# A change to a kernel

A Trainium2 kernel in raw Bass. Each change is traced through the code before it is run; then its result is given, and at the end why.

## The inputs

From the reference program:

~~~python
kernel_name = 'mk_xattn_ffn_d1_seqx_r8_46d296'
~~~

The reference program's inputs, by name, type and shape:

~~~text
x: float32 [4, 256, 128]
ctx_1024: float32 [4, 1601, 128]
L0_xattn_Wq: float32 [128, 128]
L0_xattn_bq: float32 [128]
L0_xattn_Wk: float32 [128, 128]
L0_xattn_bk: float32 [128]
L0_xattn_Wv: float32 [128, 128]
L0_xattn_bv: float32 [128]
L0_ffn_router_weight: float32 [8, 128]
L0_ffn_router_bias: float32 [8]
L0_ffn_gate_up_proj: float32 [8, 128, 512]
L0_ffn_gate_up_bias: float32 [8, 512]
L0_ffn_down_proj: float32 [8, 256, 128]
L0_ffn_down_bias: float32 [8, 128]
~~~

## The kernel

This version passes the check below. Parts that the changes do not touch are left out, as marked.

~~~python
import numpy as np
import concourse.bass as bass
from concourse import mybir
from contextlib import ExitStack
F32 = mybir.dt.float32
F32R = mybir.dt.float32r
ALU = mybir.AluOpType
ACT = mybir.ActivationFunctionType
AX = mybir.AxisListType
BATCHES, QUERIES, DIM = 4, 256, 128
KEYS = 1601
EXPERTS, HIDDEN, TOP_K = 8, 256, 2
P = 128
TILES = BATCHES * QUERIES // P
TPB = QUERIES // P
KT_FULL = KEYS // P
KT = KT_FULL + 1
K_REST = KEYS - KT_FULL * P
KEYS_EVEN = KEYS + KEYS % 2
SCALE = float(1.0 / np.sqrt(DIM).astype(np.float32))
CLIP = 100.0
EPS = 1e-5
ALPHA, LIMIT = 1.702, 7.0
E_BASE = float(np.float32(np.e))
_CW = KEYS // 4 // 2 * 2
# ... lines 26 to 34 stand in the diff
HTOK = HALF * P
# ... lines 36 to 53 stand in the diff
            return es.enter_context(nc.sbuf_tensor(name, shape, dt))
        def sem(name):
            return es.enter_context(nc.semaphore(name))
# ... lines 57 to 68 stand in the diff
        db_sb = sb("db_sb", [EXPERTS, DIM])
        ident = sb("ident", [P, P])
        before = sb("before", [P, EXPERTS, EXPERTS])
        minus_half = sb("minus_half", [P, TILES])
        e_base = sb("e_base", [P, TPB * EXPERTS])
        stats = sb("stats", [P, TILES, 6])
        mv = sb("mv", [P, TILES, 2])
        ve = sb("ve", [P, TILES])
        rstd = sb("rstd", [P, TILES])
        neg_mean = sb("neg_mean", [P, TILES])
        shift = sb("shift", [P, TILES])
        xn = sb("xn", [P, TILES, DIM])
        stats2 = sb("stats2", [P, TILES, 6])
        mv2 = sb("mv2", [P, TILES, 2])
        ve2 = sb("ve2", [P, TILES])
# ... lines 84 to 90 stand in the diff
        row_max = sb("row_max", [P, TILES, NCH + 1])
        neg_max = sb("neg_max", [P, TILES])
        row_sum = sb("row_sum", [P, TILES])
# ... lines 94 to 99 stand in the diff
        oT = sb("oT", [P, TPB * P])
        xb = sb("xb", [P, TILES, DIM])
        x1 = sb("x1", [P, TILES, DIM])
# ... lines 103 to 114 left out
        rank = sb("rank", [P, TILES, EXPERTS])
        w_route = sb("w_route", [P, TILES, EXPERTS])
        w_scaled = sb("w_scaled", [P, TILES * EXPERTS])
# ... lines 118 to 126 stand in the diff
        T = [es.enter_context(nc.psum_tensor(f"T{i}", [P, 512], F32)) for i in range(2)]
# ... lines 128 to 137 stand in the diff
        blank_ready = sem("blank_ready")
        var_ready, rstd_ready, xn_ready = sem("var_ready"), sem("rstd_ready"), sem("xn_ready")
# ... lines 140 to 149 stand in the diff
        xb_ready, inv_ready = sem("xb_ready"), sem("inv_ready")
        x2_done, x2_hi_ready, x2_lo_ready = sem("x2_done"), sem("x2_hi_ready"), sem("x2_lo_ready")
        r_done, logit_ready, ldiff_ready, exp_ready = sem("r_done"), sem("logit_ready"), sem("ldiff_ready"), sem("exp_ready")
        lmax_ready, esum_ready, esum_inv_ready = sem("lmax_ready"), sem("esum_ready"), sem("esum_inv_ready")
        prob_ready, beats_ready, route_ready = sem("prob_ready"), sem("beats_ready"), sem("route_ready")
        chain = sem("chain")
        w_ready = sem("w_ready")
        w_hi_ready = sem("w_hi_ready")
        gub1_ready = sem("gub1_ready")
        gu_done, gate_copied, up_copied = sem("gu_done"), sem("gate_copied"), sem("up_copied")
        silu_ready, up_clipped, act_ready = sem("silu_ready"), sem("up_clipped"), sem("act_ready")
        y_done, y_scaled, y_added = sem("y_done"), sem("y_scaled"), sem("y_added")
        bias_added, y_tile_added, y_tile_done = sem("bias_added"), sem("y_tile_added"), sem("y_tile_done")
        wT_done, wT_copied, db_done = sem("wT_done"), sem("wT_copied"), sem("db_done")
        first_half_ready, out_ready = sem("first_half_ready"), sem("out_ready")
        block = es.enter_context(nc.Block())
        x_v = x.rearrange("b (t p) d -> p (b t) d", p=P)
        out_v = out.rearrange("b (t p) d -> p (b t) d", p=P)
# ... lines 168 to 186 stand in the diff
            sp.wait_ge(first_half_ready, 1)
            sp.dma_start(out_v[:, 0:HALF], out_sb[:, 0:HALF]).then_inc(out_done, 16)
            for t in range(HALF, TILES, 2):
                sp.wait_ge(out_ready, t - HALF + 2)
                sp.dma_start(out_v[:, t:t + 2], out_sb[:, t:t + 2]).then_inc(out_done, 16)
            sp.wait_ge(out_done, 48)
        @block.gpsimd
        def _(pool):
            nc.gpsimd.memset(ident[:], 0.0).then_inc(const_ready, 1)
            nc.gpsimd.memset(minus_half[:], -0.5).then_inc(const_ready, 1)
            pool.wait_ge(const_ready, 2)
            nc.gpsimd.affine_select(out=ident[:], in_=ident[:], compare_op=ALU.not_equal, fill=1.0, base=0,
                                    pattern=[[-1, P]], channel_multiplier=1).then_inc(const_ready, 1)
            def inverse_root(dst, src, n, ready, k, then):
                pool.wait_ge(ready, k)
                nc.gpsimd.tensor_tensor(dst, src, minus_half[:, 0:n], ALU.pow).then_inc(then, 1)
            inverse_root(rstd[:, 0:TPB], ve[:, 0:TPB], TPB, var_ready, 1, rstd_ready)
            for j in range(1, len(PREP)):
                t0, n = PREP[j]
                inverse_root(rstd[:, t0:t0 + n], ve[:, t0:t0 + n], n, var_ready, j + 1, rstd_ready)
                pool.wait_ge(rstd_ready, j + 1)
                nc.gpsimd.tensor_tensor(shift[:, t0:t0 + n], neg_mean[:, t0:t0 + n], rstd[:, t0:t0 + n],
                                        ALU.mult).then_inc(shift_ready, 1)
# ... lines 210 to 214 left out
            pool.wait_ge(rows_in, 16)
            nc.gpsimd.tensor_tensor(xb[:], x_sb[:], bv_sb.unsqueeze(1).to_broadcast([P, TILES, DIM]),
                                    ALU.add).then_inc(xb_ready, 1)
            def router_exponentials(b):
                s = slice(b * TPB, (b + 1) * TPB)
# ... lines 220 to 226 stand in the diff
                router_exponentials(b)
            def add_expert(step, k):
                _, h = PAIR_STEPS[k]
# ... lines 230 to 233 left out
                nc.gpsimd.tensor_tensor(acc, acc, y_sb[:, k % 2, :], ALU.add).then_inc(y_added, 1)
# ... lines 235 to 242 left out
            nc.gpsimd.tensor_tensor(out_sb[:, 0:HALF, :].rearrange("p t d -> p (t d)"),
                                    x1[:, 0:HALF, :].rearrange("p t d -> p (t d)"), y_sb[:, 1, :],
                                    ALU.add).then_inc(first_half_ready, 1)
# ... lines 246 to 259 stand in the diff
                for t in range(t0, t0 + n):
                    ins = nc.scalar.activation(xn[:, t, :], x_sb[:, t, :], ACT.Identity, bias=shift[:, t:t + 1],
                                               scale=rstd[:, t:t + 1])
                ins.then_inc(xn_ready, 1)
            def copy_xT(j):
                t0, n = PREP[j]
                act.wait_ge(xT_done, j + 1)
                nc.scalar.activation(xT[:, t0 * P:(t0 + n) * P], M[:, 0:n * P], ACT.Copy).then_inc(xT_copied, 1)
# ... lines 268 to 280 stand in the diff
                act.wait_ge(negmax_ready, n + 1)
                nc.scalar.activation(pr[:, b % 2, q, 0:KEYS], sc[:, q, 0:KEYS], ACT.Exp, bias=neg_max[:, n:n + 1],
# ... lines 283 to 289 stand in the diff
                                     ACT.Copy).then_inc(t_free[bank], 1)
            def copy_oT(b):
                act.wait_ge(o_done, b + 1)
                nc.scalar.activation(oT[:], O[:, 0:TPB * P], ACT.Copy).then_inc(oT_copied, 1)
# ... lines 294 to 341 stand in the diff
            def ups(step, k, col, ih):
                act.wait_ge(gu_done, step * 4 + 2 * ih + 2)
                if not isinstance(step, int) or step >= 2:
                    act.wait_ge(act_ready, step * 2 - 2)
                nc.scalar.activation(up[:, k % 2, ih, :], S[2 * ih + 1][:], ACT.Identity,
                                     bias=gub1_sb[:, bass.ds(col + 2 + ih, 1)]).then_inc(up_copied, 1)
            def silus(step, k, ih):
                act.wait_ge(gate_copied, step * 2 + ih + 1)
                nc.scalar.activation(gate[:, k % 2, ih, :], gate[:, k % 2, ih, :], ACT.Silu,
                                     scale=ALPHA).then_inc(silu_ready, 1)
# ... lines 352 to 355 left out
            def split_w_hi(step, k, e):
                act.wait_ge(gu_done, step * 4 + 4)
                nc.scalar.activation(w_hi[k % 2][:], gu_sb[:, bass.ds(e * (2 * HIDDEN), 2 * HIDDEN)],
                                     ACT.Copy).then_inc(w_hi_ready, 1)
            def copy_wT(h):
                act.wait_ge(wT_done, h + 1)
                nc.scalar.activation(wT[:, h * HTOK:(h + 1) * HTOK], BIAS[h][0:EXPERTS, :], ACT.Copy).then_inc(wT_copied, 1)
            def scale_y(step, k, e):
                _, h = PAIR_STEPS[k]
# ... lines 365 to 367 left out
                for t in range(HALF):
                    n = h * HALF + t
                    ins = nc.scalar.activation(y_sb[:, k % 2, t * DIM:(t + 1) * DIM], T[k % 2][:, t * DIM:(t + 1) * DIM],
                                               ACT.Copy, scale=w_scaled[:, bass.ds(e * TILES + n, 1)])
# ... lines 372 to 418 left out
        def _(dve):
# ... lines 420 to 424 left out
            def moments(src, st, m, v, t0, n, then, negated=None):
                for t in range(t0, t0 + n):
                    ins = nc.vector.bn_stats(st[:, t, :], src[:, t, :])
                link(ins)
                for t in range(t0, t0 + n):
                    ins = nc.vector.bn_aggr(m[:, t, :], st[:, t, :])
                link(ins)
                if negated is not None:
                    nc.vector.tensor_scalar(negated[:, t0:t0 + n], m[:, t0:t0 + n, 0], -1.0, None, ALU.mult)
                nc.vector.tensor_scalar(v[:, t0:t0 + n], m[:, t0:t0 + n, 1], EPS, None, ALU.add).then_inc(then, 1)
            def normalise(dst, src, m, r, t0, n, ready, k, then):
                dve.wait_ge(ready, k)
                for t in range(t0, t0 + n):
                    ins = nc.vector.tensor_scalar(dst[:, t, :], src[:, t, :], m[:, t, 0:1], r[:, t:t + 1],
                                                  ALU.subtract, ALU.mult)
                ins.then_inc(then, 1)
            def split_g(j):
# ... lines 442 to 459 stand in the diff
                    dve.wait_ge(g_lo_ready, prep_of(n) + 1)
                    if b >= 1:
                        dve.wait_ge(p_ready, n - TPB + 1)
                for c in chunks:
                    c0, w, _ = SCORE_CHUNKS[c]
                    dve.wait_ge(s_done, n * NCH + c + 1)
                    nc.vector.tensor_scalar(sc[:, q, c0:c0 + w], S[c][:, 0:w], clip_hi[:, n:n + 1], None, ALU.min, ALU.max,
                                            accum_out=row_max[:, n, c:c + 1]).then_inc(s_free, 1)
            def finish_scores(b, q, between=None):
                n = b * TPB + q
                dve.wait_ge(s_free, (n + 1) * NCH)
                nc.vector.tensor_reduce(neg_max[:, n:n + 1], row_max[:, n, :], AX.X, ALU.max, negate=True).then_inc(negmax_ready, 1)
                if between:
                    between()
                nc.vector.tensor_scalar(sc[:, q, 0:KEYS], sc[:, q, 0:KEYS], row_max[:, n, NCH:NCH + 1], None,
                                        ALU.max).then_inc(clipped, 1)
            def invert_sums(b):
                s = slice(b * TPB, (b + 1) * TPB)
                dve.wait_ge(p_ready, (b + 1) * TPB)
                nc.vector.reciprocal(inv_sum[:, s], row_sum[:, s]).then_inc(inv_ready, 1)
            def residual(b):
# ... lines 481 to 483 left out
                for q in range(TPB):
                    n = b * TPB + q
                    ins = nc.vector.scalar_tensor_tensor(x1[:, n, :], O[:, q * DIM:(q + 1) * DIM], inv_sum[:, n:n + 1],
                                                         xb[:, n, :], ALU.mult, ALU.add)
# ... lines 488 to 498 left out
            def residual_variance(b):
                s = slice(b * TPB, (b + 1) * TPB)
                dve.wait_ge(mv2_ready, b + 1)
                nc.vector.tensor_scalar(ve2[:, s], mv2[:, s, 1], EPS, None, ALU.add).then_inc(var2_ready, 1)
# ... lines 503 to 506 left out
            def split_x2(b):
                s = slice(b * QUERIES, (b + 1) * QUERIES)
                dve.wait_ge(x2_hi_ready, b + 1)
                nc.vector.tensor_tensor(x2_lo[:, s], M[:, 0:QUERIES], x2_hi[:, s].bitcast(F32),
                                        ALU.subtract).then_inc(x2_lo_ready, 1)
            def add_router_bias(b):
                s = slice(b * TPB, (b + 1) * TPB)
                dve.wait_ge(r_done, b + 1)
                dve.wait_ge(rows_in, 16)
                nc.vector.tensor_tensor(logit[:, s, :], M[:, 0:TPB * EXPERTS].rearrange("p (t e) -> p t e", e=EXPERTS),
                                        rb_sb.unsqueeze(1).to_broadcast([P, TPB, EXPERTS]), ALU.add).then_inc(logit_ready, 1)
# ... lines 518 to 521 left out
            def logit_differences(b):
                s = slice(b * TPB, (b + 1) * TPB)
                dve.wait_ge(lmax_ready, b + 1)
                nc.vector.tensor_tensor(logit[:, s, :], logit[:, s, :],
                                        lmax[:, s].unsqueeze(2).to_broadcast([P, TPB, EXPERTS]),
                                        ALU.subtract).then_inc(ldiff_ready, 1)
            def half(h):
                return slice(h * HALF, (h + 1) * HALF)
            def sum_exponentials(h):
                s = half(h)
                dve.wait_ge(exp_ready, 1 + 2 * h)
                nc.vector.tensor_reduce(esum[:, s], ex[:, s, :], AX.X, ALU.add).then_inc(esum_ready, 1)
# ... lines 534 to 537 left out
            def route_probabilities(h):
                s = half(h)
                dve.wait_ge(esum_inv_ready, h + 1)
                nc.vector.tensor_tensor(prob[:, s, :], ex[:, s, :], esum_inv[:, s].unsqueeze(2).to_broadcast([P, HALF, EXPERTS]),
                                        ALU.mult).then_inc(prob_ready, 1)
            def route_compare(h):
# ... lines 544 to 547 left out
                other, own = prob[:, s, :].unsqueeze(2).to_broadcast(cube), prob[:, s, :].unsqueeze(3).to_broadcast(cube)
# ... lines 549 to 552 left out
                link(nc.vector.tensor_tensor(t4, t4, before[:].unsqueeze(1).to_broadcast(cube), ALU.mult))
                nc.vector.tensor_tensor(beats[:], beats[:], ties[:], ALU.add).then_inc(beats_ready, 1)
            def route_weights(h):
                s = half(h)
                dve.wait_ge(beats_ready, h + 1)
                link(nc.vector.tensor_reduce(rank[:, s, :], beats[:].rearrange("p (t e) j -> p t e j", e=EXPERTS), AX.X, ALU.add))
                link(nc.vector.scalar_tensor_tensor(w_route[:, s, :], rank[:, s, :], float(TOP_K), prob[:, s, :],
                                                    ALU.is_lt, ALU.mult))
                nc.vector.tensor_scalar(w_scaled[:].rearrange("p (e t) -> p t e", t=TILES)[:, s, :], w_route[:, s, :],
                                        1.0 / ALPHA, None, ALU.mult).then_inc(route_ready, 1)
            def split_w_hi(e, buf):
                nc.vector.tensor_copy(w_hi[buf][:], gu_sb[:, bass.ds(e * (2 * HIDDEN), 2 * HIDDEN)]).then_inc(w_hi_ready, 1)
            def split_w_lo(e, buf):
                dve.wait_ge(w_hi_ready, e + 1)
                nc.vector.tensor_tensor(w_lo[buf][:], gu_sb[:, bass.ds(e * (2 * HIDDEN), 2 * HIDDEN)],
# ... lines 568 to 605 stand in the diff
                    clip_scores(b, 0, range(chunks_before))
                    residual(b - 2)
                    clip_scores(b, 0, range(chunks_before, 3))
# ... lines 609 to 612 left out
                    normalise(xn2, x1, mv2, rstd2, (b - 2) * TPB, TPB, rstd2_ready, b - 1, xn2_ready)
                else:
                    clip_scores(b, 0)
                    finish_scores(b, 0)
                    dve.wait_ge(more_in, 16)
# ... lines 618 to 631 stand in the diff
                if b == 1:
                    dve.wait_ge(gu_in, 16)
                    for e in range(2):
# ... lines 635 to 639 left out
            last = BATCHES - 1
            def gates(step, k, col, ih):
                dve.wait_ge(gu_done, step * 4 + 2 * ih + 1)
                nc.vector.tensor_scalar(gate[:, k % 2, ih, :], S[2 * ih][:], gub_sb[:, bass.ds(col + ih, 1)], LIMIT,
                                        ALU.add, ALU.min).then_inc(gate_copied, 1)
            def clip_ups(step, k, ih):
                dve.wait_ge(up_copied, step * 2 + ih + 1)
                nc.vector.tensor_scalar(up[:, k % 2, ih, :], up[:, k % 2, ih, :], 1.0 + LIMIT, 1.0 - LIMIT,
                                        ALU.min, ALU.max).then_inc(up_clipped, 1)
            def products(step, k, halves=range(2)):
                for ih in halves:
# ... lines 651 to 654 left out
                    nc.vector.tensor_tensor(act_t[k % 2][:, ih, :], up[:, k % 2, ih, :], gate[:, k % 2, ih, :],
                                            ALU.mult).then_inc(act_ready, 1)
# ... lines 657 to 724 left out
            def add_bias(h):
                dve.wait_ge(db_done, h + 1)
                dve.wait_ge(y_added, STEPS - 3)
                s = slice(h * HALF, (h + 1) * HALF)
                nc.vector.tensor_tensor(x1[:, s, :], BIAS[h][:].rearrange("p (t d) -> p t d", d=DIM), x1[:, s, :],
                                        ALU.add).then_inc(bias_added, 1)
# ... lines 731 to 741 left out
            for t in range(HALF):
                n = HALF + t
                w = (EXPERTS - 2) * TILES + n
                nc.vector.scalar_tensor_tensor(x1[:, n, :], T[0][:, t * DIM:(t + 1) * DIM], w_scaled[:, w:w + 1],
                                               x1[:, n, :], ALU.mult, ALU.add).then_inc(y_tile_added, 1)
            for t in range(HALF):
# ... lines 748 to 751 left out
                nc.vector.scalar_tensor_tensor(out_sb[:, n, :], S[t][:, 0:DIM], w_scaled[:, w:w + 1],
                                               x1[:, n, :], ALU.mult, ALU.add).then_inc(out_ready, 1)
        @block.tensor
        def _(pe):
# ... lines 756 to 758 left out
                return nc.tensor.matmul(dst, a_lo, b_hi, start=False, stop=True)
            def transpose_xn(j):
# ... lines 761 to 820 stand in the diff
                        at = ((t - t0) * TPB + q) * P
                        ins = nc.tensor.transpose(T[bank][0:rows, at:at + P], pr[:, b % 2, q, t * P:t * P + rows], ident[:])
# ... lines 823 to 830 stand in the diff
                    rows = P if t < KT_FULL else K_REST
                    ins = nc.tensor.matmul(O[:, 0:TPB * P], ctx_sb[b][0:rows, t, :], pT[0:rows, t, :],
                                           start=(t == 0), stop=(t == KT - 1))
                if t == KT - 1:
                    ins.then_inc(o_done, 1)
            def project_v(b):
                pe.wait_ge(more_in, 16)
                pe.wait_ge(oT_copied, b + 1)
                for q in range(TPB):
                    ins = nc.tensor.matmul(O[:, q * DIM:(q + 1) * DIM], oT[:, q * P:(q + 1) * P], wv_sb, start=True, stop=True)
                ins.then_inc(v_done, 1)
            def transpose_x2(b):
# ... lines 843 to 845 left out
                for q in range(TPB):
                    ins = nc.tensor.transpose(M[:, q * P:(q + 1) * P], xn2[:, b * TPB + q, :], ident[:])
                ins.then_inc(x2_done, 1)
            def router(b):
                pe.wait_ge(x2_lo_ready, b + 1)
                for q in range(TPB):
                    tok = slice((b * TPB + q) * P, (b * TPB + q + 1) * P)
                    ins = three(M[:, q * EXPERTS:(q + 1) * EXPERTS], x2_hi[:, tok], x2_lo[:, tok], wr_hi[:], wr_lo[:])
# ... lines 854 to 867 stand in the diff
                        transpose_p(b, g + 1)
                    weighted_sum(b, g)
                    if part == 0 and g < 2:
# ... lines 871 to 887 stand in the diff
                scores(b, 0, [2])
                if b == BATCHES - 1:
                    project_v(b - 2)
                if b >= 2:
# ... lines 892 to 913 stand in the diff
            last = BATCHES - 1
            def gate_up(step, k, ih, loads):
                _, h = PAIR_STEPS[k]
                tok = slice(h * HTOK, (h + 1) * HTOK)
# ... lines 918 to 920 left out
                for part in range(2):
                    if isinstance(step, int) and step == 0:
                        if ih == 0 and part == 0:
                            pe.wait_ge(s_free, TILES * NCH)
                    else:
                        pe.wait_ge(up_copied if part else gate_copied, step * 2 + ih - 1)
                    col = slice((part * 2 + ih) * P, (part * 2 + ih + 1) * P)
                    three(S[2 * ih + part][:], w_hi[buf][:, col], w_lo[buf][:, col], x2_hi[:, tok], x2_lo[:, tok]).then_inc(gu_done, 1)
            def down(step, k, e, tiles_apart=False):
                if isinstance(step, int) and step < 2:
                    pe.wait_ge(t_free[k % 2], T_TOTAL[k % 2])
                else:
                    pe.wait_ge(y_scaled, step - 1)
                for t in range(HALF):
                    for ih in range(2):
                        if t == 0:
                            pe.wait_ge(act_ready, step * 2 + ih + 1)
                        dst = S[t][:, 0:DIM] if tiles_apart else T[k % 2][:, t * DIM:(t + 1) * DIM]
                        ins = nc.tensor.matmul(dst, act_t[k % 2][:, ih, t * P:(t + 1) * P],
                                               dn_sb[:, bass.ds((e * 2 + ih) * DIM, DIM)], start=(ih == 0), stop=(ih == 1))
# ... lines 941 to 969 left out
            pe.wait_ge(x1_ready, BATCHES)
# ... lines 971 to 988 left out
            pe.wait_ge(logit_ready, BATCHES)
# ... lines 990 to 998 left out
def kernel(x, ctx_1024, L0_xattn_Wq, L0_xattn_bq, L0_xattn_Wk, L0_xattn_bk, L0_xattn_Wv, L0_xattn_bv,
           L0_ffn_router_weight, L0_ffn_router_bias, L0_ffn_gate_up_proj, L0_ffn_gate_up_bias,
           L0_ffn_down_proj, L0_ffn_down_bias):
# ... lines 1002 to 1010 stand in the diff
        "in_rows": a(np.concatenate([L0_xattn_bv, L0_ffn_router_bias])),
        "in_gu": a(L0_ffn_gate_up_proj), "in_dn": a(L0_ffn_down_proj), "in_db": a(L0_ffn_down_bias),
    }
    nc = bacc.Bacc("TRN2", target_bir_lowering=False, num_devices=1)
    args = [nc.dram_tensor(n, v.shape, mybir.dt.from_np(v.dtype), kind="ExternalInput").ap() for n, v in arrays.items()]
    out = nc.dram_tensor("out_x", (BATCHES, QUERIES, DIM), F32, kind="ExternalOutput").ap()
    build(nc, *args, out)
    r = run_bass_kernel_spmd(nc, [arrays], core_ids=[0])
    return r.results[0]["out_x"]
~~~

## The check

Each version is built for the chip and then run in the instruction-level simulator with its race detector on. The run must end, and the outputs must be finite and agree with the reference within bounds. A version can fail by a data race, a semaphore race, a deadlock, NaN or inf, wrong values, a read of memory that it has not written, or a refusal by the build. The simulator fills memory that was never written with NaN and refuses most reads of bytes that still belong to an earlier tile.

## Change 1, to the kernel above

~~~diff
--- before.py
+++ after.py
@@ -26,9 +26,7 @@
 SCORE_CHUNKS = [(c * _CW, _CW, _CW) for c in range(3)] + [(3 * _CW, KEYS - 3 * _CW, KEYS_EVEN - 3 * _CW)]
 NCH = len(SCORE_CHUNKS)
 PREP = [(0, 2), (2, 3), (5, 3)]
-CTX_GROUPS = [(t, min(4, KT - t)) for t in range(0, KT, 4)]
 PT_GROUPS = [(t, min(2, KT - t)) for t in range(0, KT, 2)]
-CTX_FIRST = 4
 PAIRS = EXPERTS // 2
 WARM_UP = 10
 HALF = TILES // 2
@@ -36,18 +34,14 @@
 STEPS = 2 * EXPERTS
 PAIR_STEPS = [(0, 0), (1, 0), (0, 1), (1, 1)]
 def _transpose_bank_uses():
-    order = [("ctx", 0, g) for g in range(len(CTX_GROUPS))]
-    for b in range(BATCHES + 1):
-        for ctx_part, pt_part in (((0, 1), (0, 1, 2, 3)), ((2, 3), (4, 5, 6))):
-            order += [("ctx", b + 1, g) for g in ctx_part if b + 1 < BATCHES]
-            order += [("pt", b - 1, g) for g in pt_part if b >= 1]
     seen, found = [0, 0], {}
-    for kind, b, g in order:
-        found[kind, b, g] = (g % 2, seen[g % 2])
-        seen[g % 2] += 1
+    for b in range(BATCHES):
+        for g in range(len(PT_GROUPS)):
+            found[b, g] = (g % 2, seen[g % 2])
+            seen[g % 2] += 1
     return found, seen
 T_USE, T_TOTAL = _transpose_bank_uses()
-def build(nc, x, ctx_in, att_w, more_w, rows, gu, dn, db, out):
+def build(nc, x, ctx_in, ctxT_in, att_w, more_w, rows, gu, dn, db, out):
     es = ExitStack()
     with es:
         def sb(name, shape, dt=F32):
@@ -57,12 +51,16 @@
         x_sb = sb("x_sb", [P, TILES, DIM])
         ctx_sb = [sb(f"ctx_sb{b}", [P, KT, DIM]) for b in range(BATCHES)]
         att_sb = sb("att_sb", [P, 2 * DIM + 2])
-        wq_sb, wkT_sb, bqk_sb = att_sb[:, 0:DIM], att_sb[:, DIM:2 * DIM], att_sb[:, 2 * DIM:2 * DIM + 2]
+        wqT_sb, wkT_sb = att_sb[:, 0:DIM], att_sb[:, DIM:2 * DIM]
+        bq_sb, bk_sb = att_sb[:, 2 * DIM:2 * DIM + 1], att_sb[:, 2 * DIM + 1:2 * DIM + 2]
+        fold_sb = sb("fold_sb", [P, DIM + 3])
+        wqk_sb, qbk_sb = fold_sb[:, 0:DIM], fold_sb[:, DIM:DIM + 1]
+        g_bias, row_const = fold_sb[:, DIM + 1:DIM + 2], fold_sb[:, DIM + 2:DIM + 3]
+        clip_ends = sb("clip_ends", [P, 2])
         more_sb = sb("more_sb", [P, DIM + EXPERTS + EXPERTS * 4])
         wv_sb, wr_sb, gub_sb = more_sb[:, 0:DIM], more_sb[:, DIM:DIM + EXPERTS], more_sb[:, DIM + EXPERTS:]
         rows_sb = sb("rows_sb", [P, DIM + EXPERTS])
         bv_sb, rb_sb = rows_sb[:, 0:DIM], rows_sb[:, DIM:DIM + EXPERTS]
-        bqs_sb = sb("bqs_sb", [P, 1])
         gu_sb = sb("gu_sb", [P, EXPERTS * 2 * HIDDEN])
         gub1_sb = sb("gub1_sb", [P, EXPERTS * 4])
         dn_sb = sb("dn_sb", [P, EXPERTS * 2 * DIM])
@@ -84,7 +82,7 @@
         rstd2 = sb("rstd2", [P, TILES])
         xn2 = sb("xn2", [P, TILES, DIM])
         xT = sb("xT", [P, TILES * P])
-        qT = sb("qT", [P, TILES * P])
+        act_odd = sb("act_odd", [P, TILES * P])
         g_hi = sb("g_hi", [P, TILES * P], F32R)
         g_lo = sb("g_lo", [P, TILES * P], F32R)
         clip_hi = sb("clip_hi", [P, TILES])
@@ -94,6 +92,8 @@
         inv_sum = sb("inv_sum", [P, TILES])
         ct_hi = [sb(f"ct_hi{i}", [P, KEYS_EVEN], F32R) for i in range(2)]
         ct_lo = [sb(f"ct_lo{i}", [P, KEYS_EVEN], F32R) for i in range(2)]
+        ct_all = sb("ct_all", [P, 2 * KEYS_EVEN])
+        ct_raw = [ct_all[:, i * KEYS_EVEN:(i + 1) * KEYS_EVEN] for i in range(2)]
         sc = sb("sc", [P, TPB, KEYS_EVEN])
         pr = sb("pr", [P, 2, TPB, KEYS_EVEN])
         pT = sb("pT", [P, KT, TPB * P])
@@ -118,9 +118,9 @@
         wT = sb("wT", [EXPERTS, TILES * P])
         w_hi = [sb(f"w_hi{i}", [P, 2 * HIDDEN], F32R) for i in range(2)]
         w_lo = [sb(f"w_lo{i}", [P, 2 * HIDDEN], F32R) for i in range(2)]
-        gate = sb("gate", [P, 2, 2, HTOK])
-        up = sb("up", [P, 2, 2, HTOK])
-        act_t = [old[:].rearrange("p (c t) -> p c t", c=2) for old in (xT, qT)]
+        gate, up = [old[:, 0:4 * HTOK].rearrange("p (k c t) -> p k c t", k=2, c=2)
+                    for old in (ct_all, sc[:].rearrange("p q k -> p (q k)"))]
+        act_t = [old[:].rearrange("p (c t) -> p c t", c=2) for old in (xT, act_odd)]
         y_sb = xn2[:].rearrange("p (k t) d -> p k (t d)", k=2)
         out_sb = xn
         S = [es.enter_context(nc.psum_tensor(f"S{i}", [P, 512], F32)) for i in range(4)]
@@ -128,10 +128,11 @@
         O = es.enter_context(nc.psum_tensor("O", [P, 512], F32))
         M = es.enter_context(nc.psum_tensor("M", [P, 512], F32))
         BIAS = (O, M)
-        bq_scaled = sem("bq_scaled")
+        fold_done, fold_ready, clip_ends_ready = sem("fold_done"), sem("fold_ready"), sem("clip_ends_ready")
         x0_in, x1_in, att_in, more_in = sem("x0_in"), sem("x1_in"), sem("att_in"), sem("more_in")
         ctx_in_s = [sem(f"ctx_in{b}") for b in range(BATCHES)]
-        ctx_first_in = sem("ctx_first_in")
+        ctT_first_in = [sem(f"ctT_first_in{c}") for c in range(NCH)]
+        ctT_in_s = [sem(f"ctT_in{b}") for b in range(1, BATCHES)]
         rows_in, db_in, gu_in, dn_in, out_done = sem("rows_in"), sem("db_in"), sem("gu_in"), sem("dn_in"), sem("out_done")
         const_ready = sem("const_ready")
         pad_ready = sem("pad_ready")
@@ -140,10 +141,10 @@
         shift_ready = sem("shift_ready")
         stats2_ready, mv2_ready = sem("stats2_ready"), sem("mv2_ready")
         var2_ready, rstd2_ready, xn2_ready = sem("var2_ready"), sem("rstd2_ready"), sem("xn2_ready")
-        xT_done, xT_copied, q_done, q_copied = sem("xT_done"), sem("xT_copied"), sem("q_done"), sem("q_copied")
+        xT_done, xT_copied = sem("xT_done"), sem("xT_copied")
         g_done, g_hi_ready, g_lo_ready = sem("g_done"), sem("g_hi_ready"), sem("g_lo_ready")
         t_done, t_free = [sem("t_done0"), sem("t_done1")], [sem("t_free0"), sem("t_free1")]
-        ct_hi_ready = sem("ct_hi_ready")
+        ct_hi_ready, ct_lo_ready = sem("ct_hi_ready"), sem("ct_lo_ready")
         s_done, s_free = sem("s_done"), sem("s_free")
         negmax_ready, clipped, p_ready = sem("negmax_ready"), sem("clipped"), sem("p_ready")
         o_done, oT_copied, v_done, x1_ready = sem("o_done"), sem("oT_copied"), sem("v_done"), sem("x1_ready")
@@ -168,19 +169,27 @@
         SETUP_CONSTS = 6
         @block.sync
         def _(sp):
+            def keys_transposed(b):
+                if b >= 2:
+                    sp.wait_ge(ct_lo_ready, NCH + b - 2)
+                sp.dma_start(ct_raw[b % 2], ctxT_in[b]).then_inc(ctT_in_s[b - 1], 16)
+            def keys(b):
+                sp.dma_start(ctx_sb[b][:, 0:KT_FULL, :],
+                             ctx_in[b, 0:KT_FULL * P, :].rearrange("(p t) d -> p t d", t=KT_FULL)).then_inc(ctx_in_s[b], 16)
+                sp.dma_start(ctx_sb[b][0:K_REST, KT_FULL, :], ctx_in[b, KT_FULL * P:KEYS, :]).then_inc(ctx_in_s[b], 16)
             sp.dma_start(x_sb[:, 0:TPB], x_v[:, 0:TPB]).then_inc(x0_in, 16)
-            sp.dma_start(x_sb[:, TPB:TILES], x_v[:, TPB:TILES]).then_inc(x1_in, 16)
-            for b in range(BATCHES):
-                full = ctx_in[b, 0:KT_FULL * P, :].rearrange("(p t) d -> p t d", t=KT_FULL)
-                if b == 0:
-                    sp.dma_start(ctx_sb[b][:, 0:CTX_FIRST, :], full[:, 0:CTX_FIRST, :]).then_inc(ctx_first_in, 16)
-                    full = full[:, CTX_FIRST:, :]
-                sp.dma_start(ctx_sb[b][:, KT_FULL - full.shape[1]:KT_FULL, :], full).then_inc(ctx_in_s[b], 16)
-                sp.dma_start(ctx_sb[b][0:K_REST, KT_FULL, :], ctx_in[b, KT_FULL * P:KEYS, :]).then_inc(ctx_in_s[b], 16)
-                if b == 0:
-                    sp.dma_start(rows_sb[:], rows.partition_broadcast(P)).then_inc(rows_in, 16)
-                    sp.dma_start(more_sb[:], more_w).then_inc(more_in, 16)
+            for c, (c0, _, w) in enumerate(SCORE_CHUNKS):
+                sp.dma_start(ct_raw[0][:, c0:c0 + w], ctxT_in[0][:, c0:c0 + w]).then_inc(ctT_first_in[c], 16)
+            keys_transposed(1)
+            keys(0)
+            sp.dma_start(rows_sb[:], rows.partition_broadcast(P)).then_inc(rows_in, 16)
+            sp.dma_start(more_sb[:], more_w).then_inc(more_in, 16)
+            keys_transposed(2)
+            keys(1)
             sp.dma_start(gu_sb[:].rearrange("p (e n) -> p e n", e=EXPERTS), gu.rearrange("e h n -> h e n")).then_inc(gu_in, 16)
+            keys_transposed(3)
+            keys(2)
+            keys(3)
             sp.dma_start(dn_sb[:].rearrange("p (e c h) -> p e c h", e=EXPERTS, c=2),
                          dn.rearrange("e (c p) h -> p e c h", p=P)).then_inc(dn_in, 16)
             sp.dma_start(db_sb[:], db).then_inc(db_in, 16)
@@ -220,7 +229,13 @@
                 pool.wait_ge(ldiff_ready, b + 1)
                 nc.gpsimd.tensor_tensor(ex[:, s, :], e_base[:].rearrange("p (t e) -> p t e", e=EXPERTS),
                                         logit[:, s, :], ALU.pow).then_inc(exp_ready, 1)
-            for b in range(BATCHES):
+            for b in range(1, BATCHES):
+                pool.wait_ge(ct_hi_ready, NCH + b)
+                nc.gpsimd.tensor_tensor(ct_lo[b % 2][:], ct_raw[b % 2], ct_hi[b % 2][:].bitcast(F32),
+                                        ALU.subtract).then_inc(ct_lo_ready, 1)
+                if b == 2:
+                    inverse_root(rstd2[:, 0:TPB], ve2[:, 0:TPB], TPB, var2_ready, 1, rstd2_ready)
+            for b in range(1, BATCHES):
                 s = slice(b * TPB, (b + 1) * TPB)
                 inverse_root(rstd2[:, s], ve2[:, s], TPB, var2_ready, b + 1, rstd2_ready)
             for b in range(HALF // TPB, BATCHES):
@@ -246,14 +261,12 @@
         @block.scalar
         def _(act):
             act.dma_start(att_sb[:], att_w).then_inc(att_in, 16)
+            act.dma_start(x_sb[:, TPB:TILES], x_v[:, TPB:TILES]).then_inc(x1_in, 16)
             act.wait_ge(pad_ready, 1)
             nc.scalar.activation(neg_max[:, 0:1], inv_sum[:, 0:1], ACT.Exp)
-            def evict_q(j):
-                t0, n = PREP[j]
-                act.wait_ge(q_done, j + 1)
-                act.wait_ge(bq_scaled, 1)
-                nc.scalar.activation(qT[:, t0 * P:(t0 + n) * P], M[:, 0:n * P], ACT.Identity, bias=bqs_sb[:],
-                                     scale=SCALE).then_inc(q_copied, 1)
+            def copy_fold():
+                act.wait_ge(fold_done, 1)
+                nc.scalar.activation(fold_sb[:], M[:, 0:DIM + 3], ACT.Copy, scale=SCALE).then_inc(fold_ready, 1)
             def normalise(j):
                 t0, n = PREP[j]
                 act.wait_ge(shift_ready, j)
@@ -268,13 +281,17 @@
             def split_g(j):
                 t0, n = PREP[j]
                 act.wait_ge(g_done, j + 1)
-                nc.scalar.activation(g_hi[:, t0 * P:(t0 + n) * P], M[:, 0:n * P], ACT.Copy).then_inc(g_hi_ready, 1)
-            def split_ctx(b, g):
-                t0, n = CTX_GROUPS[g]
-                bank, before_it = T_USE["ctx", b, g]
-                w = min(n * P, KEYS - t0 * P)
-                act.wait_ge(t_done[bank], before_it + 1)
-                nc.scalar.activation(ct_hi[b % 2][:, t0 * P:t0 * P + w], T[bank][:, 0:w], ACT.Copy).then_inc(ct_hi_ready, 1)
+                nc.scalar.activation(g_hi[:, t0 * P:(t0 + n) * P], M[:, 0:n * P], ACT.Identity,
+                                     bias=g_bias).then_inc(g_hi_ready, 1)
+            def split_first(c):
+                c0, _, w = SCORE_CHUNKS[c]
+                act.wait_ge(ctT_first_in[c], 16)
+                nc.scalar.activation(ct_hi[0][:, c0:c0 + w], ct_raw[0][:, c0:c0 + w], ACT.Copy).then_inc(ct_hi_ready, 1)
+            def split_keys(b):
+                act.wait_ge(ctT_in_s[b - 1], 16)
+                if b >= 2:
+                    act.wait_ge(s_done, (b - 1) * TPB * NCH)
+                nc.scalar.activation(ct_hi[b % 2][:], ct_raw[b % 2], ACT.Copy).then_inc(ct_hi_ready, 1)
             def exponentials(b, q):
                 n = b * TPB + q
                 act.wait_ge(clipped, n + 1)
@@ -283,7 +300,7 @@
                                      accum_out=row_sum[:, n:n + 1]).then_inc(p_ready, 1)
             def copy_pT(b, g):
                 t0, n = PT_GROUPS[g]
-                bank, before_it = T_USE["pt", b, g]
+                bank, before_it = T_USE[b, g]
                 rows = P if t0 < KT_FULL else K_REST
                 act.wait_ge(t_done[bank], before_it + 1)
                 nc.scalar.activation(pT[0:rows, t0:t0 + n, :].rearrange("p t q -> p (t q)"), T[bank][0:rows, 0:n * TPB * P],
@@ -294,48 +311,35 @@
             def split_x2(b):
                 act.wait_ge(x2_done, b + 1)
                 nc.scalar.activation(x2_hi[:, b * QUERIES:(b + 1) * QUERIES], M[:, 0:QUERIES], ACT.Copy).then_inc(x2_hi_ready, 1)
+            copy_fold()
+            split_first(0)
             copy_xT(0)
-            split_ctx(0, 0)
-            evict_q(0)
-            split_ctx(0, 1)
+            split_first(1)
             split_g(0)
-            split_ctx(0, 2)
-            split_ctx(0, 3)
+            split_first(2)
+            split_first(3)
             normalise(1)
+            copy_xT(1)
+            split_keys(1)
+            split_g(1)
             normalise(2)
-            copy_xT(1)
-            split_ctx(1, 0)
-            split_ctx(1, 1)
-            evict_q(1)
             exponentials(0, 0)
-            split_ctx(1, 2)
-            split_ctx(1, 3)
-            split_g(1)
-            split_ctx(2, 0)
-            split_ctx(2, 1)
+            copy_xT(2)
+            split_g(2)
             exponentials(0, 1)
+            split_keys(2)
             for b in range(1, BATCHES):
-                if b + 1 < len(PREP):
-                    copy_xT(b + 1)
                 for g in range(4):
                     copy_pT(b - 1, g)
-                if b + 1 < len(PREP):
-                    evict_q(b + 1)
-                if b + 1 < BATCHES:
-                    split_ctx(b + 1, 2)
-                    split_ctx(b + 1, 3)
                 if b >= 2:
                     split_x2(b - 2)
                 exponentials(b, 0)
-                if b + 1 < len(PREP):
-                    split_g(b + 1)
                 for g in range(4, len(PT_GROUPS)):
                     copy_pT(b - 1, g)
                 exponentials(b, 1)
                 copy_oT(b - 1)
                 if b + 2 < BATCHES:
-                    split_ctx(b + 2, 0)
-                    split_ctx(b + 2, 1)
+                    split_keys(b + 2)
             last = BATCHES - 1
             act.wait_ge(ldiff_ready, HALF // TPB)
             nc.scalar.activation(ex[:, 0:HALF, :], logit[:, 0:HALF, :], ACT.Exp).then_inc(exp_ready, 1)
@@ -442,18 +446,21 @@
                 t0, n = PREP[j]
                 s = slice(t0 * P, (t0 + n) * P)
                 dve.wait_ge(g_hi_ready, j + 1)
-                nc.vector.tensor_tensor(g_lo[:, s], M[:, 0:n * P], g_hi[:, s].bitcast(F32), ALU.subtract)
-                nc.vector.tensor_scalar(clip_hi[:, t0:t0 + n], M[:, 3 * P:3 * P + n], -1.0, CLIP, ALU.mult, ALU.add)
-                nc.vector.tensor_scalar(row_max[:, t0:t0 + n, NCH], M[:, 3 * P:3 * P + n], -1.0, -CLIP,
+                nc.vector.scalar_tensor_tensor(g_lo[:, s], M[:, 0:n * P], g_bias, g_hi[:, s].bitcast(F32),
+                                               ALU.add, ALU.subtract)
+                nc.vector.tensor_scalar(clip_hi[:, t0:t0 + n], M[:, 3 * P:3 * P + n], -1.0, clip_ends[:, 0:1],
+                                        ALU.mult, ALU.add)
+                nc.vector.tensor_scalar(row_max[:, t0:t0 + n, NCH], M[:, 3 * P:3 * P + n], -1.0, clip_ends[:, 1:2],
                                         ALU.mult, ALU.add).then_inc(g_lo_ready, 1)
-            def split_ctx(b, g):
-                t0, n = CTX_GROUPS[g]
-                bank, _ = T_USE["ctx", b, g]
-                w = min(n * P, KEYS - t0 * P)
-                s = slice(t0 * P, t0 * P + w)
-                dve.wait_ge(ct_hi_ready, b * len(CTX_GROUPS) + g + 1)
-                nc.vector.tensor_tensor(ct_lo[b % 2][:, s], T[bank][:, 0:w], ct_hi[b % 2][:, s].bitcast(F32),
-                                        ALU.subtract).then_inc(t_free[bank], 1)
+            def split_first(c):
+                c0, _, w = SCORE_CHUNKS[c]
+                dve.wait_ge(ct_hi_ready, c + 1)
+                nc.vector.tensor_tensor(ct_lo[0][:, c0:c0 + w], ct_raw[0][:, c0:c0 + w],
+                                        ct_hi[0][:, c0:c0 + w].bitcast(F32), ALU.subtract).then_inc(ct_lo_ready, 1)
+            def find_clip_ends():
+                dve.wait_ge(fold_ready, 1)
+                nc.vector.tensor_scalar(clip_ends[:, 0:1], row_const, -1.0, CLIP, ALU.mult, ALU.add)
+                nc.vector.tensor_scalar(clip_ends[:, 1:2], row_const, -1.0, -CLIP, ALU.mult, ALU.add).then_inc(clip_ends_ready, 1)
             def clip_scores(b, q, chunks=range(NCH)):
                 n = b * TPB + q
                 if chunks[0] == 0:
@@ -568,38 +575,28 @@
                                         w_hi[buf][:].bitcast(F32), ALU.subtract).then_inc(w_ready, 1)
             def prep_of(n):
                 return next(j for j, (t0, m) in enumerate(PREP) if t0 <= n < t0 + m)
-            nc.vector.memset(qT[:, 0:P], 0.0).then_inc(blank_ready, 1)
-            for i in range(2):
-                nc.vector.memset(ct_hi[i][:, KEYS:KEYS_EVEN].bitcast(F32), 0.0)
-                ins = nc.vector.memset(ct_lo[i][:, KEYS:KEYS_EVEN].bitcast(F32), 0.0)
+            nc.vector.memset(act_odd[:, 0:P], 0.0).then_inc(blank_ready, 1)
             nc.vector.memset(inv_sum[:, 0:1], 0.0).then_inc(pad_ready, 1)
             dve.wait_ge(x0_in, 16)
             moments(x_sb, stats, mv, ve, 0, TPB, var_ready)
+            find_clip_ends()
             normalise(xn, x_sb, mv, rstd, 0, TPB, rstd_ready, 1, xn_ready)
-            dve.wait_ge(att_in, 16)
-            nc.vector.tensor_scalar(bqs_sb[:], bqk_sb[:, 0:1], SCALE, None, ALU.mult).then_inc(bq_scaled, 1)
+            split_first(0)
             dve.wait_ge(x1_in, 16)
-            for j in range(1, len(PREP)):
-                t0, n = PREP[j]
-                moments(x_sb, stats, mv, ve, t0, n, var_ready, neg_mean)
-            split_ctx(0, 0)
-            split_ctx(0, 1)
+            moments(x_sb, stats, mv, ve, *PREP[1], var_ready, neg_mean)
+            split_first(1)
+            dve.wait_ge(clip_ends_ready, 1)
             split_g(0)
-            split_ctx(0, 2)
-            split_ctx(0, 3)
+            split_first(2)
+            split_first(3)
             clip_scores(0, 0)
             finish_scores(0, 0)
-            split_ctx(1, 0)
-            split_ctx(1, 1)
+            moments(x_sb, stats, mv, ve, *PREP[2], var_ready, neg_mean)
+            split_g(1)
             clip_scores(0, 1)
-            split_ctx(1, 2)
-            split_ctx(1, 3)
-            split_g(1)
+            split_g(2)
             finish_scores(0, 1)
             for b in range(1, BATCHES):
-                if b + 1 < BATCHES:
-                    split_ctx(b + 1, 0)
-                    split_ctx(b + 1, 1)
                 if b >= 2:
                     invert_sums(b - 2)
                     chunks_before = 1 if b + 1 < BATCHES else 2
@@ -618,14 +615,9 @@
                     nc.vector.tensor_scalar(gub1_sb[:], gub_sb, 1.0, None, ALU.add).then_inc(gub1_ready, 1)
                     link(nc.vector.tensor_copy(wr_hi[:], wr_sb))
                     nc.vector.tensor_tensor(wr_lo[:], wr_sb, wr_hi[:].bitcast(F32), ALU.subtract)
-                if b + 1 < BATCHES:
-                    split_ctx(b + 1, 2)
-                    split_ctx(b + 1, 3)
                 if b >= 2:
                     split_x2(b - 2)
                 clip_scores(b, 1)
-                if b + 1 < len(PREP):
-                    split_g(b + 1)
                 if b >= 2:
                     add_router_bias(b - 2)
                 finish_scores(b, 1)
@@ -761,60 +753,49 @@
                 t0, n = PREP[j]
                 if j == 0:
                     pe.wait_ge(const_ready, 3)
+                    pe.wait_ge(fold_ready, 1)
                 else:
                     pe.wait_ge(g_lo_ready, j)
                 pe.wait_ge(xn_ready, j + 1)
                 for t in range(n):
                     ins = nc.tensor.transpose(M[:, t * P:(t + 1) * P], xn[:, t0 + t, :], ident[:])
                 ins.then_inc(xT_done, 1)
-            def project_q(j):
-                t0, n = PREP[j]
+            def fold_weights():
                 pe.wait_ge(att_in, 16)
-                pe.wait_ge(xT_copied, j + 1)
-                nc.tensor.matmul(M[:, 0:n * P], wq_sb, xT[:, t0 * P:(t0 + n) * P], start=True, stop=True).then_inc(q_done, 1)
+                nc.tensor.matmul(M[:, 0:DIM], wqT_sb, wkT_sb, start=True, stop=True)
+                nc.tensor.matmul(M[:, DIM:DIM + 1], wqT_sb, bk_sb, start=True, stop=True)
+                nc.tensor.matmul(M[:, DIM + 1:DIM + 2], wkT_sb, bq_sb, start=True, stop=True)
+                nc.tensor.matmul(M[:, DIM + 2:DIM + 3], bq_sb.to_broadcast([P, P]), bk_sb, start=True,
+                                 stop=True).then_inc(fold_done, 1)
             def fold_keys(j):
                 t0, n = PREP[j]
-                pe.wait_ge(q_copied, j + 1)
-                nc.tensor.matmul(M[:, 0:n * P], wkT_sb, qT[:, t0 * P:(t0 + n) * P], start=True, stop=True)
+                pe.wait_ge(xT_copied, j + 1)
+                nc.tensor.matmul(M[:, 0:n * P], wqk_sb, xT[:, t0 * P:(t0 + n) * P], start=True, stop=True)
                 for t in range(n):
-                    ins = nc.tensor.matmul(M[:, 3 * P + t:3 * P + t + 1], qT[:, (t0 + t) * P:(t0 + t + 1) * P],
-                                           bqk_sb[:, 1:2], start=True, stop=True)
+                    ins = nc.tensor.matmul(M[:, 3 * P + t:3 * P + t + 1], xT[:, (t0 + t) * P:(t0 + t + 1) * P],
+                                           qbk_sb, start=True, stop=True)
                 ins.then_inc(g_done, 1)
-            def transpose_ctx(b, g):
-                t0, n = CTX_GROUPS[g]
-                bank, before_it = T_USE["ctx", b, g]
-                if b == 0 and t0 + n <= CTX_FIRST:
-                    pe.wait_ge(ctx_first_in, 16)
-                else:
-                    pe.wait_ge(ctx_in_s[b], 32)
-                if before_it:
-                    pe.wait_ge(t_free[bank], before_it)
-                for t in range(t0, t0 + n):
-                    rows = P if t < KT_FULL else K_REST
-                    ins = nc.tensor.transpose(T[bank][:, (t - t0) * P:(t - t0) * P + rows], ctx_sb[b][0:rows, t, :],
-                                              ident[0:rows, 0:rows])
-                ins.then_inc(t_done[bank], 1)
             def scores(b, q, chunks):
                 n = b * TPB + q
                 tok = slice(n * P, (n + 1) * P)
-                if n == 0 and chunks[0] == 0:
-                    pe.wait_ge(pad_ready, 1)
                 if chunks[0] == 0:
                     pe.wait_ge(g_lo_ready, next(j for j, (t0, m) in enumerate(PREP) if t0 <= n < t0 + m) + 1)
                 for c in chunks:
                     c0, _, w = SCORE_CHUNKS[c]
-                    if q == 0:
-                        bank, before_it = T_USE["ctx", b, (c0 + w - 1) // P // CTX_GROUPS[0][1]]
-                        pe.wait_ge(t_free[bank], before_it + 1)
+                    if n == 0:
+                        pe.wait_ge(ct_lo_ready, c + 1)
+                    elif q == 0 and c == 0:
+                        pe.wait_ge(ct_lo_ready, NCH + b)
                     if n:
                         pe.wait_ge(s_free, (n - 1) * NCH + c + 1)
                     three(S[c][:, 0:w], g_hi[:, tok], g_lo[:, tok], ct_hi[b % 2][:, c0:c0 + w],
                           ct_lo[b % 2][:, c0:c0 + w]).then_inc(s_done, 1)
             def transpose_p(b, g):
                 t0, n = PT_GROUPS[g]
-                bank, before_it = T_USE["pt", b, g]
+                bank, before_it = T_USE[b, g]
                 pe.wait_ge(p_ready, (b + 1) * TPB)
-                pe.wait_ge(t_free[bank], before_it)
+                if before_it:
+                    pe.wait_ge(t_free[bank], before_it)
                 for t in range(t0, t0 + n):
                     rows = P if t < KT_FULL else K_REST
                     for q in range(TPB):
@@ -823,8 +804,10 @@
                 ins.then_inc(t_done[bank], 1)
             def weighted_sum(b, g):
                 t0, n = PT_GROUPS[g]
-                bank, before_it = T_USE["pt", b, g]
+                bank, before_it = T_USE[b, g]
                 pe.wait_ge(t_free[bank], before_it + 1)
+                if g == 0:
+                    pe.wait_ge(ctx_in_s[b], 32)
                 if g == 0 and b:
                     pe.wait_ge(x1_ready, b)
                 for t in range(t0, t0 + n):
@@ -854,14 +837,10 @@
                 ins.then_inc(r_done, 1)
             pe.wait_ge(blank_ready, 1)
             for _ in range(WARM_UP):
-                nc.tensor.matmul(S[0][:, 0:P], qT[:, 0:P], qT[:, 0:P], start=True, stop=True)
+                nc.tensor.matmul(S[0][:, 0:P], act_odd[:, 0:P], act_odd[:, 0:P], start=True, stop=True)
+            fold_weights()
             transpose_xn(0)
-            transpose_ctx(0, 0)
-            project_q(0)
-            transpose_ctx(0, 1)
             fold_keys(0)
-            transpose_ctx(0, 2)
-            transpose_ctx(0, 3)
             def sum_part(b, part):
                 for g in range(3) if part == 0 else range(3, len(PT_GROUPS)):
                     if part == 1 and g + 1 < len(PT_GROUPS):
@@ -871,17 +850,11 @@
                         transpose_p(b, g + 2)
             scores(0, 0, range(NCH))
             transpose_xn(1)
-            transpose_ctx(1, 0)
-            transpose_ctx(1, 1)
-            project_q(1)
+            fold_keys(1)
             scores(0, 1, range(NCH))
-            transpose_ctx(1, 2)
-            transpose_ctx(1, 3)
-            fold_keys(1)
+            transpose_xn(2)
+            fold_keys(2)
             for b in range(1, BATCHES):
-                if b + 1 < BATCHES:
-                    transpose_ctx(b + 1, 0)
-                    transpose_ctx(b + 1, 1)
                 scores(b, 0, [0, 1])
                 if 2 <= b < BATCHES - 1:
                     project_v(b - 2)
@@ -892,22 +865,13 @@
                     transpose_p(b - 1, 0)
                     transpose_p(b - 1, 1)
                 scores(b, 0, [3])
-                if b + 1 < len(PREP):
-                    transpose_xn(b + 1)
                 if b == 1:
                     transpose_p(0, 0)
                     transpose_p(0, 1)
                 sum_part(b - 1, 0)
-                if b + 1 < len(PREP):
-                    project_q(b + 1)
-                if b + 1 < BATCHES:
-                    transpose_ctx(b + 1, 2)
-                    transpose_ctx(b + 1, 3)
                 if b >= 2:
                     transpose_x2(b - 2)
                 scores(b, 1, range(NCH))
-                if b + 1 < len(PREP):
-                    fold_keys(b + 1)
                 if b >= 2:
                     router(b - 2)
                 sum_part(b - 1, 1)
@@ -1002,9 +966,13 @@
     import concourse.bacc as bacc
     from concourse.bass_utils import run_bass_kernel_spmd
     a = np.ascontiguousarray
+    ctxT = np.zeros((BATCHES, DIM, KEYS_EVEN), np.float32)
+    ctxT[:, :, 0:KT_FULL * P] = (np.asarray(ctx_1024)[:, 0:KT_FULL * P].reshape(BATCHES, P, KT_FULL, DIM)
+                                 .transpose(0, 3, 2, 1).reshape(BATCHES, DIM, KT_FULL * P))
+    ctxT[:, :, KT_FULL * P:KEYS] = np.asarray(ctx_1024)[:, KT_FULL * P:].transpose(0, 2, 1)
     arrays = {
-        "in_x": a(x), "in_ctx": a(ctx_1024),
-        "in_att_w": a(np.concatenate([L0_xattn_Wq, np.asarray(L0_xattn_Wk).T, np.asarray(L0_xattn_bq)[:, None],
+        "in_x": a(x), "in_ctx": a(ctx_1024), "in_ctxT": ctxT,
+        "in_att_w": a(np.concatenate([np.asarray(L0_xattn_Wq).T, np.asarray(L0_xattn_Wk).T, np.asarray(L0_xattn_bq)[:, None],
                                       np.asarray(L0_xattn_bk)[:, None]], axis=1)),
         "in_more_w": a(np.concatenate([L0_xattn_Wv, np.asarray(L0_ffn_router_weight).T,
                                        np.asarray(L0_ffn_gate_up_bias).reshape(EXPERTS * 4, P).T], axis=1)),
~~~

### Trace

1. Hunks in order.
- Constants: the ctx groups go. `_transpose_bank_uses` counts only softmax transposes. `build` gains `ctxT_in`.
- SBUF: `wqT_sb`, `fold_sb` [P,131], `clip_ends`, `act_odd` for `qT`, `ct_all`/`ct_raw`. `gate` and `up` become views of `ct_all` and `sc`.
- Semaphores: `fold_done`, `fold_ready`, `clip_ends_ready`, `ctT_first_in[4]`, `ctT_in_s[3]`, `ct_lo_ready` are new. `bq_scaled`, `q_done`, `q_copied`, `ctx_first_in` go.
- SP: transposed key loads into `ct_raw`. The second x load moves to ACT's queue.
- Pool: `ct_lo` for b=1..3, with the first `rstd2` pulled forward.
- ACT and DVE: `copy_fold`, `split_first`, `split_keys`, biased `split_g`, new order, pad memsets removed.
- PE: `fold_weights`, no ctx transposes or `project_q`, new waits.
- Host: `ctxT` array, Wq transposed.

2. Algebra. `wqT_sb` has the output dim on partitions, so `matmul(M[:,0:DIM], wqT_sb, wkT_sb)` gives Wq·Wkᵀ. As stationary against `xT` that yields Wk·Wqᵀ·xᵀ. `qbk` is Wq·bk, `g_bias` is Wk·bq, and `row_const` is bq·bk in every partition through the broadcast stationary operand. All are scaled once, in `copy_fold`. `clip_hi` = CLIP − row_const − x·qbk, which matches the old bound. `g_hi` rounds M+bias and `g_lo` is (M + g_bias) − g_hi. The values agree.

3. Are the four `start=True` matmuls in one bank harmful? Per the Trainium skill's PSUM page, `first_mm` clears bits over the bank, not data. None of the four accumulates later, and columns 0 to 130 are all written before `copy_fold` reads them.

4. Host layout. `ctx_sb[p,t]` holds key p*12+t. The reshape (B,128,12,D) with transpose (0,3,2,1) puts that key in column t*128+p, the column order of `pT`. The last 65 keys fill 1536..1600, and column 1601 is zero from `np.zeros`. Argument order x, ctx, ctxT, att_w matches `build`.

5. The pad memsets are gone. Who writes column 1601 of `ct_hi`/`ct_lo`? Chunks are (0,400), (400,400), (800,400), (1200,402), ending at 1602. `split_first` uses the third field, 402, and later batches write whole rows. Every byte is written.

6. Does `ct_lo_ready`, incremented by both DVE and Pool, allow a false match? DVE supplies 1..4 and Pool supplies 5..7. Pool b=1 waits `ct_hi_ready` 5, made by ACT `split_keys(1)`, which stands behind `copy_xT(1)` and its `xT_done` 2. PE increments that after `scores(0,0)` has waited for `ct_lo_ready` 4. Pool therefore cannot increment before DVE's fourth, and the waits for 1..4 have one meaning. `ct_hi_ready` comes from ACT alone.

7. Reloads. `ct_raw[0]` for b=2 waits count 4. All DVE reads are complete, and ACT's reads precede them through `ct_hi_ready`. `ct_raw[1]` for b=3 waits 5, so Pool's b=1 read and ACT's split are done. `ct_hi[0]` for b=2 waits `s_done` 8, and `ct_hi[1]` for b=3 16, the last reads of batches 0 and 1. Pool's `ct_lo` write inherits this from `ct_hi_ready` 6 and 7. Scores at b=1,2,3 wait 5,6,7.

8. `ctx_in_s[b]` at 32 is exactly two DMAs, each adding 16. Each DMA in `ctT_first_in` and `ctT_in_s` has its own semaphore, so no partial count from another DMA can satisfy a wait.

9. M and fold data. `transpose_xn(0)` waits `fold_ready` before overwriting M, and this also covers PE's reads of `wqk_sb` and `qbk_sb`. ACT's read of `g_bias`, written by ACT itself, follows `g_done`, whose chain includes PE's wait on `fold_ready`. DVE waits `fold_ready` in `find_clip_ends`. It waits `clip_ends_ready` before the pointer reads; that increment sits on the second write, behind the first in DVE's FIFO. `fold_keys(j)` waits `xT_copied` before overwriting M, and `transpose_xn(j)` waits `g_lo_ready` j.

10. Could the start-up order lock? ACT: fold, first(0), xT0, first(1), g0, first(2), first(3), normalise1, xT1, keys1, g1, normalise2, exp(0,0), xT2, g2, exp(0,1), keys2. DVE normalises batch 0 after `fold_ready`, which needs only `att_in`. `normalise(1)` needs PREP[1] moments, issued before DVE `split_g(0)`. `normalise(2)` needs PREP[2] moments, issued after `finish_scores(0,0)`, which needs only the first scores. DVE `split_g(1)` then needs ACT `split_g(1)`, already ahead of `normalise(2)`. PE `transpose_xn(2)` needs `xn_ready` 3 before exp(0,0). No cycle.

11. Pool sits in `inverse_root(... var2_ready, 1)` before `ct_lo` for b=3. Batch 0's variance comes in DVE's b=2 pass and needs scores(2), whose `ct_lo` is already issued, and `oT_copied` 1, from ACT's b=1 pass. `split_keys(3)` follows that copy. Its `rstd2_ready` count stays 1,2,3,4 as the later loop starts at b=1. Batch 3 scores need 7, reached before the second root. No cycle there either.

12. T banks: seven groups give bank 0 the counts 0..3 and bank 1 0..2 per batch; the totals are 16 and 12. PE issues groups 0..6 in order and ACT copies in order. First use has `before_it` 0 and skips the wait; batch 1 starts at 4 and 3. The `down` waits use the new totals.

13. `gate` covers `ct_all` columns 0..2047, reaching into `ct_raw[1]`. Its first write waits `gu_done` 1, behind PE's `s_free` 32. All scores, hence `ct_lo_ready` 7 and both readers of the raw keys, are complete.

14. `up` covers flattened `sc` 0..2047, so q=0 and 446 columns of q=1. The last reader is ACT `exponentials(3,1)`, after DVE's `clipped` 8. The writer `ups` is also ACT, later in its stream. This is a write after a read on one engine. PE's tail placement of the first `gate_up` is left out, so a semaphore edge cannot be confirmed. DVE's last touch of `sc` is ordered by `clipped`.

15. x1 load: DVE waits `x1_in`; ACT's read follows `shift_ready`. Pool's `xb` read follows `var_ready` 2 and 3. Pool subtracts SBUF operands only. `scalar_tensor_tensor` has one PSUM tensor plus a pointer scalar. SBUF shrinks: 16 KiB is freed against about 13.4 KB added.

16. Weighing: no fault was found. The riskiest new access is ACT's write of `up` over `sc`. The shared `ct_lo_ready` is next, closed by `copy_xT(1)` ahead of `split_keys(1)`. Small residual risk lies in the stride-zero stationary operand and in unseen tail lines. The forecast is a pass.

Verdict before the run: it passes the check (chance of passing: 86 in 100).

### Result

The version passed the check. It also gave the right result on a Trainium2 chip.

## Why change 1 passed

A near version failed with a data race:

~~~text
RaceCondition: Single-core race (core 0)
WRITE(ct_all) without proper synchronization with prior op READ(ct_all) which is DVE instruction #26, but this WRITE is only synchronized with DVE instructions through #25. The current op is SDMA packets on HWDGE queue of SP (qSPDynamicHW) engines 0,1,2,3,4,5,6,7,8,9,10,11,12,13,14,15 (#10 on engine 0).
Prior Instruction I-787 : DVE TensorTensor wait:S[ct_hi_ready]>=4 out=[dt.float32r@ct_lo0_set+1200:[[1602, 128], [1, 402]]] in=[dt.float32@ct_all_set+1200:[[3204, 128], [1, 402]], dt.float32@ct_hi0_set+1200:[[1602, 128], [1, 402]]] op=AluOpType.subtract  update:S[ct_lo_ready]++1
[cut]
~~~

From that version to this one:

~~~diff
--- before.py
+++ after.py
@@ -172,5 +172,5 @@
             def keys_transposed(b):
                 if b >= 2:
-                    sp.wait_ge(ct_lo_ready, NCH - 2 + b - 1)
+                    sp.wait_ge(ct_lo_ready, NCH + b - 2)
                 sp.dma_start(ct_raw[b % 2], ctxT_in[b]).then_inc(ctT_in_s[b - 1], 16)
             def keys(b):
@@ -187,6 +187,6 @@
             keys_transposed(2)
             keys(1)
+            sp.dma_start(gu_sb[:].rearrange("p (e n) -> p e n", e=EXPERTS), gu.rearrange("e h n -> h e n")).then_inc(gu_in, 16)
             keys_transposed(3)
-            sp.dma_start(gu_sb[:].rearrange("p (e n) -> p e n", e=EXPERTS), gu.rearrange("e h n -> h e n")).then_inc(gu_in, 16)
             keys(2)
             keys(3)
~~~

The place most easily broken is the reuse of `ct_raw[0]`. Batch 2's keys are loaded over batch 0's, which DVE reads in four `split_first` calls, each adding 1 to `ct_lo_ready`. The DMA writes all 1602 columns, so it must wait for the fourth call. `sp.wait_ge(ct_lo_ready, NCH + b - 2)` gives 4 at b=2.

The near version used `NCH - 2 + b - 1`, which is 3. Its message names the uncovered reader: the DVE subtract with `wait:S[ct_hi_ready]>=4` at `ct_all_set+1200`, width 402. That is `split_first(3)`, ordered only "through #25". The message does not print the DMA's operands; it is likely `keys_transposed(2)`.

At b=3 the passing wait is 5, which includes Pool's subtract from `ct_raw[1]`. The near wait was 4, leaving that read uncovered by this wait (not run as a separate failure).

The count has one meaning because Pool's first increment needs `ct_hi_ready` 5. ACT's `split_keys(1)` makes it behind `copy_xT(1)`, whose transposes PE issues after `scores(0, 0)` has waited for `ct_lo_ready` 4.

The deciding rule, from the code and the message, is that an overwrite that waits on the readers' own count must wait for the increment of the last read.

The trace in hindsight. Step 7 decided it: it computed 4 and 5 for the two reloads and named the readers covered. Step 6 supplied the needed proof that Pool cannot fill DVE's counts. Both recount correctly.

Step 10 has one false clause: `fold_ready`, "which needs only `att_in`". PE's fold also stands behind `pe.wait_ge(blank_ready, 1)`, and ACT's copy behind `act.wait_ge(pad_ready, 1)`. DVE makes both before it waits for `fold_ready`, so no cycle follows.

Step 14 left PE's unseen tail order open and leaned on ACT's queue order for `up` over `sc`. The result shows that this version passes there without showing which edge orders it. The result also settles the residual doubt of step 16 about the stride-zero stationary operand, in the simulator and on the chip run.

To carry over. When a DMA reloads a buffer that was read in several pieces, compute its wait for each reload and check that it equals the count of the last piece's read, and that no other engine sharing the semaphore can reach that count first.
